# A change to a kernel

A Trainium2 kernel in Tile for eight cores. Each change is traced through the code before it is run; then its result is given, and at the end why.

## The inputs

From the reference program:

~~~python
kernel_name = 'mk_sandwich_d1_jaxref_r4_06d1b7'
~~~

The reference program's inputs, by name, type and shape, before any split over the cores:

~~~text
L0_attn_x: bfloat16 [8, 512, 256]
L0_attn_in_proj_w: bfloat16 [1024, 256]
L0_attn_conv_w: bfloat16 [512, 1, 4]
L0_attn_conv_b: bfloat16 [512]
L0_attn_x_proj_w: bfloat16 [33, 512]
L0_attn_dt_proj_w: bfloat16 [512, 1]
L0_attn_dt_proj_b: bfloat16 [512]
L0_attn_A_log: bfloat16 [512, 16]
L0_attn_D: bfloat16 [512]
L0_attn_out_proj_w: bfloat16 [256, 512]
L0_ffn_Wq: bfloat16 [16, 256, 64]
L0_ffn_Wk: bfloat16 [16, 256, 64]
L0_ffn_Wv: bfloat16 [16, 8, 256, 64]
L0_ffn_Wo: bfloat16 [16, 8, 64, 256]
L0_ffn_Wsel_v: bfloat16 [16, 8, 256]
L0_ffn_Wsel_o: bfloat16 [16, 8, 256]
L0_ffn_ln1_g: bfloat16 [256]
L0_ffn_ln1_b: bfloat16 [256]
L0_ffn_ln2_g: bfloat16 [256]
L0_ffn_ln2_b: bfloat16 [256]
L0_ffn_W1: bfloat16 [256, 1024]
L0_ffn_b1: bfloat16 [1024]
L0_ffn_W2: bfloat16 [1024, 256]
L0_ffn_b2: bfloat16 [256]
~~~

## The kernel

This version passes the check below.

~~~python
from contextlib import ExitStack
import numpy as np
import concourse.bass as bass
from concourse import mybir
BF = mybir.dt.bfloat16
F32 = mybir.dt.float32
F16 = mybir.dt.float16
FR = mybir.dt.float32r
I32 = mybir.dt.int32
A = mybir.ActivationFunctionType
O = mybir.AluOpType
AX = mybir.AxisListType
EPS = 1e-5
WVO = 9
A4K = 17
def input_shard_spec():
    return {"L0_attn_x": (("core_a", "core_b", "hbm"), None, None)}
def _tables():
    half = 16
    inv = 10000.0 ** (-np.arange(half, dtype=np.float32) / half)
    ang = np.arange(512, dtype=np.float32)[:, None] * inv[None, :].astype(np.float32)
    c, s = np.cos(ang).T, np.sin(ang).T
    cos = np.tile(np.stack([c, c], 1).reshape(32, 512), (4, 1))
    sin = np.tile(np.stack([-s, s], 1).reshape(32, 512), (4, 1))
    return np.stack([cos, sin], 1).astype(np.float16)
def kernel(tc, ins, outs):
    nc = tc.nc
    out = outs[0]
    I = {k.replace("L0_attn_", "").replace("L0_ffn_", "f_"): v for k, v in ins.items()}
    PSUM = bass.MemoryType.PSUM
    V, S, G, T, Y = nc.vector, nc.scalar, nc.gpsimd, nc.tensor, nc.sync
    E = mybir.EngineType
    cosin_d = nc.inline_tensor(_tables(), name="cosin")
    ident_d = nc.inline_tensor(np.eye(128, dtype=np.float32), name="ident32")
    c_dram = nc.dram_tensor("c_scratch", [16, 512], F32)
    a_dram = nc.dram_tensor("a_scratch", [16, 128, 4, 512], BF)
    g_dram = nc.dram_tensor("g_scratch", [128, 512], BF)
    def bcast_rows(ap, n):
        return ap.rearrange("(o d) -> o d", o=1).to_broadcast([128, n])
    top = ExitStack()
    cp = top.enter_context(tc.tile_pool(name="const", bufs=1))
    small = top.enter_context(tc.tile_pool(name="small", bufs=1))
    big = top.enter_context(tc.tile_pool(name="big", bufs=1))
    ms = ExitStack()
    mp = ms.enter_context(tc.tile_pool(name="mamba", bufs=1))
    rot = ms.enter_context(tc.tile_pool(name="rot", bufs=3))
    ysc = ExitStack()
    dbps = ms.enter_context(tc.tile_pool(name="dbps", bufs=4, space=PSUM))
    yps = ms.enter_context(tc.tile_pool(name="yps", bufs=1, space=PSUM))
    xt = mp.tile([128, 4, 256], BF, name="xt")
    w_in = mp.tile([128, 8, 256], BF, name="w_in")
    ident = cp.tile([128, 128], F32, name="ident")
    convw = cp.tile([128, 4, 4], BF, name="convw")
    vecs = cp.tile([128, 4, 4], BF, name="vecs")
    Alog = cp.tile([128, 4, 16], BF, name="Alog")
    w_xp = mp.tile([33, 512], BF, name="w_xp")
    lncol = cp.tile([128, 4], BF, name="lncol")
    w_out = mp.tile([128, 2, 512], BF, name="w_out")
    w_sel = mp.tile([128, 2, 256], BF, name="w_sel")
    identb = cp.tile([128, 128], BF, name="identb")
    identh = cp.tile([128, 128], F16, name="identh")
    identr = mp.tile([128, 128], FR, name="identr")
    mhalf = cp.tile([128, 4], F32, name="mhalf")
    epst = cp.tile([128, 1], F32, name="epst")
    dgc = rot.tile([128, 4, 128], BF, name="dgc", tag="y1", bufs=2)
    xs3 = rot.tile([128, 2, 512], F16, name="xs3", tag="hh", bufs=4)
    x1 = big.tile([128, 4, 256], F32, name="x1")
    xn2 = big.tile([128, 4, 256], F32, name="xn2")
    xh = big.tile([128, 2, 512], F16, name="xh")
    xl = big.tile([128, 2, 512], F16, name="xl")
    wselT = cp.tile([128, 2, 256], BF, name="wselT")
    w_inT = mp.tile([128, 2, 1024], BF, name="w_inT")
    w_xpT = mp.tile([128, 4, 33], BF, name="w_xpT")
    w_outT = mp.tile([128, 4, 256], FR, name="w_outT")
    st0 = small.tile([128, 4, 6], F32, name="st0")
    mv0 = small.tile([128, 4, 2], F32, name="mv0")
    xn0 = mp.tile([128, 4, 256], F32, name="xn0", tag="u")
    x0h = mp.tile([128, 2, 512], F16, name="x0h")
    x0l = mp.tile([128, 2, 512], F16, name="x0l")
    vecf = cp.tile([128, 4, 4], F32, name="vecf")
    convf = cp.tile([128, 4, 4], F32, name="convf")
    xc = mp.tile([128, 4, 512], F32, name="xc")
    xcs = mp.tile([128, 2, 4, 512], F16, name="xcs", tag="yg")
    xch, xcl = xcs[:, 0], xcs[:, 1]
    BCs = mp.tile([32, 512], F32, name="BCs")
    Bn = mp.tile([128, 4, 16], F32, name="Bn")
    sz = mp.tile([128, 4, 512], F32, name="sz")
    dt = mp.tile([128, 4, 512], F32, name="dt")
    Aneg = cp.tile([128, 4, 16], F32, name="Aneg")
    uT = mp.tile([128, 4, 512], FR, name="uT")
    def rstd(var_ap, n, name):
        ve = small.tile([128, n], F32, name=name + "_ve")
        rs = small.tile([128, n], F32, name=name + "_rs")
        V.tensor_scalar(ve[:], var_ap, EPS, None, O.add)
        G.tensor_tensor(rs[:], ve[:], mhalf[:, :n], O.pow)
        return rs
    def ln_one(src, name):
        st = small.tile([128, 6], F32, name=name + "_st")
        mv = small.tile([128, 2], F32, name=name + "_mv")
        V.bn_stats(st[:], src)
        V.bn_aggr(mv[:], st[:])
        return mv[:, 0:1], rstd(mv[:, 1:2], 1, name)[:, 0:1]
    def transp_group(srcs, dst, idt, dt_, copy, tag="db"):
        ps = (dbps if tag == "db" else yps).tile([128, 512], dt_, name="tp", tag=tag)
        n = srcs[0].shape[0]
        for i, s_ in enumerate(srcs):
            T.transpose(ps[:, i * n : i * n + n], s_, idt[:n, :n])
        copy(dst, ps[:, : n * len(srcs)])
    cpA = lambda d, s_: S.activation(d, s_, A.Copy)
    def w_in_group(k, half, tag):
        transp_group([w_in[:, half * 4 + m, k * 128 : k * 128 + 128] for m in range(4)],
                     w_inT[:, k, half * 512 : half * 512 + 512], identb, BF, cpA, tag)
    def in_proj(ps, m):
        i = 0
        for k in range(2):
            for src in (x0h, x0l):
                T.matmul(ps[:], w_inT[:, k, m * 128 : m * 128 + 128], src[:, k], start=i == 0, stop=i == 3)
                i += 1
    bcps = []
    def front():
        Y.dma_start(out=xt[:], in_=I["x"][0].rearrange("(t p) d -> p t d", p=128))
        S.dma_start(out=w_in[:, 0:4], in_=I["in_proj_w"][0:512, :].rearrange("(m p) k -> p m k", p=128))
        Y.dma_start(out=ident[:], in_=ident_d[:, :])
        with nc.allow_non_contiguous_dma(reason="small parameter vectors"):
            Y.dma_start(out=Alog[:], in_=I["A_log"].rearrange("(m p) n -> p m n", p=128))
            S.dma_start(out=w_in[:, 4:8], in_=I["in_proj_w"][512:1024, :].rearrange("(m p) k -> p m k", p=128))
            Y.dma_start(out=convw[:], in_=I["conv_w"].rearrange("(m p) o k -> p m (o k)", p=128))
            Y.dma_start(out=vecs[:, 0], in_=I["conv_b"].rearrange("(m p) -> p m", p=128))
            Y.dma_start(out=w_xp[:], in_=I["x_proj_w"][:, :])
            Y.dma_start(out=vecs[:, 1], in_=I["dt_proj_b"].rearrange("(m p) -> p m", p=128))
            Y.dma_start(out=vecs[:, 3], in_=I["dt_proj_w"].rearrange("(m p) o -> p (m o)", p=128))
            Y.dma_start(out=vecs[:, 2], in_=I["D"].rearrange("(m p) -> p m", p=128))
        S.preload_act_table_set("natural_log_exp_and_others")
        G.memset(mhalf[:], -0.5)
        G.memset(epst[:], EPS)
        for t in range(4):
            V.bn_stats(st0[:, t], xt[:, t])
        for t in range(4):
            V.bn_aggr(mv0[:, t], st0[:, t])
        G.tensor_copy(identb[:], ident[:])
        rs0 = small.tile([128, 4], F32, name="rs0")
        S.activation(rs0[:], mv0[:, :, 1], A.Ln, bias=epst[:])
        S.activation(rs0[:], rs0[:], A.Exp, scale=-0.5)
        S.activation(Aneg[:], Alog[:], A.Exp)
        S.preload_act_table_set("silu_and_others")
        G.tensor_copy(convf[:], convw[:])
        for k in range(4):
            G.tensor_scalar(dgc[:, k], ident[:], convf[:, 3, k : k + 1], None, O.mult)
        for k in range(2):
            w_in_group(k, 0, "db")
        for k in range(2):
            w_in_group(k, 1, f"yacc{k}")
        psx = yps.tile([128, 4, 64], BF, name="tpx", tag="yacc2")
        for m in range(4):
            T.transpose(psx[:, m, :33], w_xp[:, m * 128 : m * 128 + 128], identb[:33, :33])
        S.activation(w_xpT[:], psx[:, :, :33], A.Copy)
        G.tensor_copy(vecf[:], vecs[:])
        for t in range(4):
            V.tensor_scalar(xn0[:, t], xt[:, t], mv0[:, t, 0:1], rs0[:, t : t + 1], O.subtract, O.mult)
        for k in range(2):
            ps = dbps.tile([128, 512], F32, name="tp", tag="db")
            for t in range(4):
                T.transpose(ps[:, t * 128 : t * 128 + 128], xn0[:, t, k * 128 : k * 128 + 128], ident[:])
            S.activation(x0h[:, k], ps[:], A.Copy)
            V.tensor_tensor(x0l[:, k], ps[:], x0h[:, k], O.subtract)
        V.tensor_scalar(Aneg[:], Aneg[:], -1.0, None, O.mult)
        G.tensor_copy(identr[:], ident[:])
        xs, accs, zs = {}, {}, {}
        for m in (0, 3, 1, 2):
            xs[m] = dbps.tile([128, 512], F32, name="xs", tag="db")
            in_proj(xs[m], m)
        def z_proj(m):
            zs[m] = yps.tile([128, 512], F32, name="zp", tag=f"yacc{m}")
            in_proj(zs[m], 4 + m)
        def acc_init(m):
            accs[m] = rot.tile([128, 512], F32, name="acc", tag="dA", bufs=4)
            S.activation(accs[m][:], xs[m][:], A.Identity, bias=vecf[:, 0, m : m + 1], scale=convf[:, m, 3:4])
        def taps(m):
            for sft in (1, 2, 3):
                V.scalar_tensor_tensor(accs[m][:, sft:], xs[m][:, : 512 - sft], convf[:, m, 3 - sft : 4 - sft], accs[m][:, sft:], O.mult, O.add)
        def silu_x(m, src, bias, eng):
            S.activation(xch[:, m], src, A.Silu, bias=bias)
            S.activation(xc[:, m], src, A.Silu, bias=bias)
            eng.tensor_tensor(xcl[:, m], xc[:, m], xch[:, m], O.subtract)
        def x_dt(m):
            for src in (xch, xcl):
                T.matmul(dtr[:], w_xpT[:, m, 0:1].to_broadcast([128, 128]), src[:, m], start=m == 0 and src is xch, stop=m == 2 and src is xcl)
        def x_bc(m):
            for src in (xch, xcl):
                T.matmul(bcp[:], w_xpT[:, m, 1:33], src[:, m], start=m == 0 and src is xch, stop=m == 2 and src is xcl)
        def silu_z(m):
            S.activation(sz[:, m], zs[m][:], A.Silu)
        acc_init(0)
        taps(0)
        S.activation(xs3[:, 0], xs[3][:], A.Copy)
        acc_init(1)
        V.tensor_tensor(xs3[:, 1], xs[3][:], xs3[:, 0], O.subtract)
        z_proj(0)
        z_proj(1)
        acc_init(2)
        taps(1)
        silu_x(0, accs[0][:], 0.0, G)
        cv3 = yps.tile([128, 512], F32, name="cv3", tag="yacc3")
        for sft in range(4):
            for w in range(2):
                T.matmul(cv3[:, sft:], dgc[:, 3 - sft], xs3[:, w, : 512 - sft], start=sft == 0 and w == 0, stop=sft == 3 and w == 1)
        silu_z(0)
        z_proj(2)
        dtr = yps.tile([128, 512], F32, name="dtr", tag="yacc0")
        bcp = dbps.tile([32, 512], F32, name="bcp", tag="db")
        bcps.append(bcp)
        x_dt(0)
        x_bc(0)
        taps(2)
        silu_x(1, accs[1][:], 0.0, G)
        silu_x(3, cv3[:], vecf[:, 0, 3:4], G)
        z_proj(3)
        x_dt(1)
        x_bc(1)
        x_dt(3)
        silu_z(1)
        silu_x(2, accs[2][:], 0.0, V)
        x_dt(2)
        x_bc(3)
        x_bc(2)
        silu_z(2)
        silu_z(3)
        S.preload_act_table(A.Softplus)
        u = mp.tile([128, 4, 512], F32, name="u", tag="u")
        for m in range(4):
            S.activation(dt[:, m], dtr[:], A.Softplus, bias=vecf[:, 1, m : m + 1], scale=vecf[:, 3, m : m + 1])
        S.preload_act_table_set("natural_log_exp_and_others")
        return u
    def u_mul(u, m):
        (V if m < 2 else G).tensor_tensor(u[:, m], dt[:, m], xc[:, m], O.mult)
    def u_transp(u, m):
        ps = dbps.tile([128, 4, 128], F32, name="tp", tag="db")
        for t in range(4):
            T.transpose(ps[:, t], u[:, m, t * 128 : t * 128 + 128], ident[:])
        V.tensor_copy(uT[:, :, m * 128 : m * 128 + 128], ps[:])
    cosin = cp.tile([128, 2, 512], F16, name="cosin_t")
    wqg = big.tile([128, 2, 3, 2, 16, 32], BF, name="wqg")
    lnp = cp.tile([128, 2, 256], BF, name="lnp")
    wv = [cp.tile([128, 2, 2, 8, 64], BF, name=f"wv{i}", tag="wvo", bufs=WVO) for i in range(8)]
    loads = [lambda: Y.dma_start(out=w_out[:], in_=I["out_proj_w"].rearrange("(m p) k -> p m k", p=128))]
    for j, nm in enumerate(("f_Wsel_v", "f_Wsel_o")):
        loads.append(lambda j=j, nm=nm: Y.dma_start(out=w_sel[:, j], in_=I[nm].rearrange("h e d -> (h e) d")))
    loads.append(lambda: Y.dma_start(out=cosin[:], in_=cosin_d[:, :, :]))
    for j, nm in enumerate(("f_Wq", "f_Wk")):
        for k in range(2):
            for w in (0, 2):
                loads.append(lambda j=j, k=k, nm=nm, w=w: Y.dma_start(out=wqg[:, j, w, k], in_=I[nm][:, k * 128 : k * 128 + 128, w * 16 : w * 16 + 32].rearrange("h d p -> d h p")))
    for i in range(8):
        for h in range(2):
            for k in range(2):
                loads.append(lambda i=i, h=h, k=k: Y.dma_start(out=wv[i][:, h, k], in_=I["f_Wv"][2 * i + h, :, k * 128 : k * 128 + 128, :].rearrange("e d p -> d e p")))
    def small_loads():
        with nc.allow_non_contiguous_dma(reason="small parameter vectors"):
            for j, nm in enumerate(("f_ln1_g", "f_ln1_b")):
                Y.dma_start(out=lncol[:, 2 * j : 2 * j + 2], in_=I[nm].rearrange("(k p) -> p k", p=128))
        for j, nm in enumerate(("f_ln2_g", "f_ln2_b")):
            Y.dma_start(out=lnp[:, j], in_=bcast_rows(I[nm], 256))
    loads.append(small_loads)
    order = [(n, m) for n in range(12) for m in range(4)] + [(n, m) for m in range(4) for n in range(12, 16)]
    NS = len(order)
    yacc = []
    cbs, dgs, dAs, dbs, hhs, hcs = {}, {}, {}, {}, {}, {}
    first_use = {}
    for i, (n, m) in enumerate(order):
        first_use.setdefault(n, i)
    def load_cb(n):
        cbs[n] = rot.tile([128, 512], F32, name="cb", tag="cb", bufs=6)
        Y.dma_start(out=cbs[n][:], in_=c_dram[n : n + 1, :].to_broadcast([128, 512]))
    def mk_dg(n, t):
        if t == 0:
            dgs[n] = rot.tile([128, 4, 128], FR, name="dg", bufs=5)
        if n < 1:
            V.tensor_scalar(dgs[n][:, t], ident[:], Bn[:, t, n : n + 1], None, O.mult)
            return
        S.activation(dgs[n][:, t], ident[:], A.Copy, scale=Bn[:, t, n : n + 1])
    def mk_dA(i):
        n, m = order[i]
        dAs[i] = rot.tile([128, 512], F32, name="dA", tag="dA", bufs=4)
        S.activation(dAs[i][:], dt[:, m], A.Exp, scale=Aneg[:, m, n : n + 1])
    def mk_db(i):
        n, m = order[i]
        dbs[i] = dbps.tile([128, 512], F32, name="db", tag="db")
        for t in range(4):
            T.matmul(dbs[i][:, t * 128 : t * 128 + 128], uT[:, t, m * 128 : m * 128 + 128], dgs[n][:, t], start=True, stop=True)
    def scan(i):
        hhs[i] = rot.tile([128, 512], F32, name="hh", tag="hh", bufs=4)
        V.tensor_tensor_scan(hhs[i][:], dAs[i][:], dbs[i][:], 0.0, O.mult, O.add)
    def mulC(i, eng):
        hcs[i] = rot.tile([128, 512], FR, name="hc", bufs=8)
        eng.tensor_tensor(hcs[i][:], hhs[i][:], cbs[order[i][0]][:], O.mult)
    started, left = set(), {m: 16 for m in range(4)}
    def ysum(i):
        n, m = order[i]
        left[m] -= 1
        T.matmul(yacc[m][:], identr[:], hcs[i][:], start=m not in started, stop=left[m] == 0)
        started.add(m)
    yg = mp.tile([128, 4, 512], FR, name="yg", tag="yg")
    def gate_y(m):
        y1 = rot.tile([128, 512], F32, name="y1", tag="y1", bufs=2)
        V.scalar_tensor_tensor(y1[:], xc[:, m], vecf[:, 2, m : m + 1], yacc[m][:], O.mult, O.add)
        (V if m >= 2 else G).tensor_tensor(yg[:, m], y1[:], sz[:, m], O.mult)
    pieces = [(n, t) for n in range(16) for t in range(4)]
    LAG = 6
    with tc.manual_schedule(engines={E.PE, E.DVE, E.Activation, E.Pool, E.SP}):
        u = front()
        yacc += [yps.tile([128, 512], F32, name=f"yacc{m}", tag=f"yacc{m}") for m in range(4)]
        u_mul(u, 0)
        u_mul(u, 2)
        u_mul(u, 3)
        V.tensor_copy(BCs[:], bcps[0][:])
        u_mul(u, 1)
        Y.dma_start(out=c_dram[:, :], in_=BCs[16:32, :])
        for n in range(4):
            load_cb(n)
        u_transp(u, 0)
        bnp = dbps.tile([128, 4, 32], F32, name="bnp", tag="db")
        for t in range(4):
            T.transpose(bnp[:, t], BCs[:, t * 128 : t * 128 + 128], ident[:32, :32])
        V.tensor_copy(Bn[:], bnp[:, :, 0:16])
        for t in range(4):
            mk_dg(0, t)
        u_transp(u, 1)
        mk_dA(0)
        mk_db(0)
        mk_dA(1)
        pi = 4
        li = 0
        for i in range(NS + LAG):
            if i < NS:
                if i % 4 == 0 and i // 4 + 4 < 16:
                    load_cb(i // 4 + 4)
                while li < len(loads) and li < (i + 1) * 0.9:
                    loads[li]()
                    li += 1
                if i < 3:
                    mk_db(i + 1)
                    scan(i)
                    mulC(i, G)
                    if i < 2:
                        u_transp(u, i + 2)
                if i + 2 < NS:
                    for _ in range(2 if i < 4 else 1):
                        if pi < 64:
                            mk_dg(*pieces[pi])
                            pi += 1
                    if i >= 40 and pi < 64:
                        mk_dg(*pieces[pi])
                        pi += 1
                    mk_dA(i + 2)
                    if i >= 2:
                        mk_db(i + 2)
                if i >= 3:
                    scan(i)
                    mulC(i, V if i % 10 == 7 or i in (61, 63) else G)
            if i >= LAG:
                ysum(i - LAG)
            if i in (59, 63, 66):
                gate_y((59, 63, 66).index(i))
            if i == NS - 1:
                for half in range(2):
                    transp_group([w_out[:, half, m * 128 : m * 128 + 128] for m in range(4)], w_outT[:, :, half * 128 : half * 128 + 128], identb, BF, lambda d, s_: S.activation(d, s_.rearrange("p (m q) -> p m q", m=4), A.Copy))
            if i == NS + 1:
                for j in range(2):
                    transp_group([w_sel[:, j, k * 128 : k * 128 + 128] for k in range(2)], wselT[:, :, j * 128 : j * 128 + 128], identb, BF, lambda d, s_: S.activation(d, s_.rearrange("p (m q) -> p m q", m=2), A.Copy))
            if i == NS - 1:
                S.preload_act_table_set("natural_log_exp_and_others")
        gate_y(3)
    lncf = cp.tile([128, 4], F32, name="lncf")
    nm1 = cp.tile([128, 4], F32, name="nm1")
    def ln_stats(src, name):
        st = small.tile([128, 6], F32, name=name + "_st")
        V.bn_stats(st[:], src)
        return st
    def ln_var(st, name):
        mv = small.tile([128, 2], F32, name=name + "_mv")
        rs = small.tile([128, 1], F32, name=name + "_rs")
        V.bn_aggr(mv[:], st[:])
        S.activation(rs[:], mv[:, 1:2], A.Ln, bias=epst[:])
        S.activation(rs[:], rs[:], A.Exp, scale=-0.5)
        return mv[:, 0:1], rs[:]
    def ln_act(src, name):
        return ln_var(ln_stats(src, name), name)
    gv = big.tile([128, 4, 128], F32, name="gv")
    lgs0 = big.tile([128, 64, 8], F32, name="lgs0")
    go4 = big.tile([128, 4, 16, 4, 8], F16, name="go4")
    GT = {}
    def gates_mm(half, ps_pool, ps_tag, sb):
        lg = ps_pool.tile([128, 2, 32, 8], F32, name="lg", tag=ps_tag)
        for t2 in range(2):
            i = 0
            t = half * 2 + t2
            for k in range(2):
                for src in (xh, xl):
                    T.matmul(lg[:, t2].rearrange("p g e -> p (g e)"), src[:, k, t * 128 : t * 128 + 128], wselT[:, k], start=i == 0, stop=i == 3)
                    i += 1
        GT[half] = lg, sb
    def gates_copy(half, lgs=None):
        lg, sb = GT[half]
        lgs = sb("lgs") if lgs is None else lgs
        S.activation(lgs, lg[:].rearrange("p t g e -> p (t g) e"), A.Copy)
        GT[half] = lgs, sb
    def gates_sig(half):
        lgs, sb = GT[half]
        sg = sb("sg")
        S.activation(sg, lgs, A.Exp, scale=-1.0)
        S.activation(sg, sg, A.Ln, bias=1.0)
        S.activation(sg, sg, A.Exp, scale=-1.0)
        GT[half] = lgs, sg, sb
    def gates_dve(half):
        flat = lambda a: a.rearrange("p g e -> p (g e)")
        lgf, sg, sb = GT[half]
        eq, L2 = sb("eq"), sb("L2")
        m1 = small.tile([128, 64], F32, name="gm1", tag="gm1")
        m2 = small.tile([128, 64], F32, name="gm2", tag="gm2")
        V.tensor_reduce(m1[:], lgf, AX.X, O.max)
        yield
        V.tensor_tensor(eq, lgf, m1[:, :, None].to_broadcast([128, 64, 8]), O.is_ge)
        yield
        V.scalar_tensor_tensor(flat(L2), flat(eq), -1e30, flat(lgf), O.mult, O.add)
        yield
        V.tensor_reduce(m2[:], L2, AX.X, O.max)
        yield
        V.tensor_tensor(eq, lgf, m2[:, :, None].to_broadcast([128, 64, 8]), O.is_ge)
        yield
        eq4 = eq.rearrange("p (t g) e -> p t g e", t=2)
        sg4 = sg.rearrange("p (t g) e -> p t g e", t=2)
        V.tensor_tensor(gv[:, half * 2 : half * 2 + 2].rearrange("p t (g e) -> p t g e", e=8), eq4[:, :, 0:16], sg4[:, :, 0:16], O.mult)
        for t2 in range(2):
            G.tensor_tensor(eq4[:, t2, 16:32], eq4[:, t2, 16:32], sg4[:, t2, 16:32], O.mult)
            G.tensor_copy(go4[:, half * 2 + t2], eq4[:, t2, 16:32, None, :].to_broadcast([128, 16, 4, 8]))
    M = {}
    def mid_p(t, ms_):
        if 0 in ms_:
            M[t, "op"] = dbps.tile([128, 256], F32, name="op", tag="db")
        for m in ms_:
            T.matmul(M[t, "op"][:], yg[:, m, t * 128 : t * 128 + 128], w_outT[:, m], start=m == 0, stop=m == 3)
    def ln_pair(srcs, name, between=lambda: None):
        sts = [ln_stats(s_, f"{name}{i}") for i, s_ in enumerate(srcs)]
        mv = small.tile([128, 2, 2], F32, name=name + "_mv")
        rs = small.tile([128, 2], F32, name=name + "_rs")
        for i in range(2):
            V.bn_aggr(mv[:, i], sts[i][:])
        between()
        S.activation(rs[:], mv[:, :, 1], A.Ln, bias=epst[:])
        S.activation(rs[:], rs[:], A.Exp, scale=-0.5)
        return mv, rs
    def mid_x1(h, mv, rs):
        for i in range(2):
            t = 2 * h + i
            V.scalar_tensor_tensor(x1[:, t], M[t, "op"][:], rs[:, i : i + 1], xt[:, t], O.mult, O.add)
        G.tensor_tensor(nm1[:, 2 * h : 2 * h + 2], mv[:, :, 0], rs[:], O.mult)
    def mid_norm(h, mv, rs):
        nmr = small.tile([128, 1], F32, name=f"nmr{h}")
        V.tensor_scalar(nmr[:], mv[:, 0, 0:1], rs[:, 0:1], -1.0, O.mult, O.mult)
        S.activation(xn2[:, 2 * h], x1[:, 2 * h], A.Identity, bias=nmr[:], scale=rs[:, 0:1])
        V.tensor_scalar(xn2[:, 2 * h + 1], x1[:, 2 * h + 1], mv[:, 1, 0:1], rs[:, 1:2], O.subtract, O.mult)
    def mid_T(t):
        M[t, "tp"] = yps.tile([128, 2, 128], F32, name=f"xT{t}", tag=f"yacc{t}")
        for k in range(2):
            T.transpose(M[t, "tp"][:, k], xn2[:, t, k * 128 : k * 128 + 128], ident[:])
    def mid_h(t):
        S.activation(xh[:, :, t * 128 : t * 128 + 128], M[t, "tp"][:], A.Copy)
    def mid_l(t):
        V.tensor_tensor(xl[:, :, t * 128 : t * 128 + 128], M[t, "tp"][:], xh[:, :, t * 128 : t * 128 + 128], O.subtract)
    with tc.manual_schedule(engines={E.PE, E.DVE, E.Activation, E.Pool}):
        for t in range(4):
            mid_p(t, range(3))
        for t in range(4):
            mid_p(t, (3,))
        for j in (1, 0):
            for k in range(2):
                G.tensor_copy(wqg[:, j, 1, k].rearrange("p h (q two) -> p h two q", two=2), wqg[:, j, 0, k].rearrange("p h (two q) -> p h two q", two=2))
        a0 = ln_pair([M[t, "op"][:] for t in (0, 1)], "ln1a")
        a1 = ln_pair([M[t, "op"][:] for t in (2, 3)], "ln1b")
        mid_x1(0, *a0)
        b0 = ln_pair([x1[:, t] for t in (0, 1)], "ln2a")
        mid_x1(1, *a1)
        mid_norm(0, *b0)
        mid_T(1)
        mid_T(0)
        b1 = ln_pair([x1[:, t] for t in (2, 3)], "ln2b", lambda: mid_h(1))
        mid_h(0)
        mid_l(1)
        mid_norm(1, *b1)
        mid_l(0)
        gates_mm(0, dbps, "db", None)
        mid_T(3)
        mid_T(2)
        gates_copy(0, lgs0[:])
        mid_h(3)
        mid_h(2)
        mid_l(3)
        mid_l(2)
        G.tensor_copy(lncf[:], lncol[:])
        G.tensor_copy(identh[:], ident[:])
    ms.close()
    es = ExitStack()
    ap_ = es.enter_context(tc.tile_pool(name="attn", bufs=1, reuse_waits="tile"))
    goT = ap_.tile([128, 4, 512], F16, name="goT")
    vv = ap_.tile([128, 4, 16, 64], F16, name="vv")
    ones = ap_.tile([128, 32], BF, name="ones")
    G.memset(ones[:], 1.0)
    amax = ap_.tile([128, 4], F32, name="amax")
    okb = ap_.tile([128, 4], BF, name="okb")
    okc = ap_.tile([1, 1], I32, name="okc")
    att = [ap_.tile([128, 4, 512], BF, name=f"att{h}", tag="a4k", bufs=A4K) for h in range(16)]
    v2s, v1s, pbs = ExitStack(), ExitStack(), ExitStack()
    obp = es.enter_context(tc.tile_pool(name="obp", bufs=6, reuse_waits="tile"))
    pA = v2s.enter_context(tc.tile_pool(name="psA", bufs=4, space=PSUM, side="right", reuse_waits="tile"))
    v2 = v2s.enter_context(tc.tile_pool(name="vfin", bufs=2, side="right", reuse_waits="tile"))
    pB = pbs.enter_context(tc.tile_pool(name="psB", bufs=2, space=PSUM, reuse_waits="tile"))
    vr = v1s.enter_context(tc.tile_pool(name="vrot", bufs=2, reuse_waits="tile"))
    QK = vr.tile([128, 2, 2, 4, 512], F16, name="QK", bufs=1)
    def gate_bufs():
        pair = v2.tile([128, 1024], F32, name="pair", tag="gV", bufs=3)
        def get(nm):
            if nm in ("eq", "L2"):
                o = 512 if nm == "L2" else 0
                return pair[:, o : o + 512].rearrange("p (g e) -> p g e", e=8)
            return v2.tile([128, 64, 8], F32, name=nm, tag="gS")[:]
        return get
    abs_ = {}
    def qk_group(j, g):
        ab = vr.tile([128, 2, 512], F16, name="ab", tag="ab", bufs=3)
        abs_[j, g] = ab
        for w in (1, 2):
            ps = pA.tile([128, 512], F32, name="qr", tag="A")
            for k in range(2):
                T.matmul(ps[:], wqg[:, j, w, k, g * 4 : g * 4 + 4].rearrange("p h q -> p (h q)"), xh[:, k], start=k == 0, stop=k == 1)
            S.activation(ab[:, 0] if w < 2 else QK[:, j, 1, g], ps[:], A.Copy)
            if w == 1:
                pair = ab[:].rearrange("(a two) w s -> two a w s", two=2)
                for d0 in range(2):
                    Y.dma_start(out=pair[d0, :, 1], in_=pair[1 - d0, :, 0])
    def rope(j, g):
        ab = abs_[j, g]
        V.tensor_tensor(ab[:], ab[:], cosin[:], O.mult)
        V.tensor_tensor(QK[:, j, 0, g], ab[:, 0], ab[:, 1], O.add)
    def scores(g, t):
        pss = [pB.tile([128, 2, 512], F32, name="sc", tag="B") for _ in range(2)]
        for part in range(2):
            for hj in range(4):
                r = hj * 32
                T.matmul(pss[hj // 2][:, hj % 2], QK[r : r + 32, 1, part, g, t * 128 : t * 128 + 128], QK[r : r + 32, 0, part, g], start=part == 0, stop=part == 1, tile_position=(r, 0))
        for hj in range(4):
            S.activation(att[g * 4 + hj][:, t], pss[hj // 2][:, hj % 2], A.Exp, scale=0.125)
    def go_transp(g):
        ps = pA.tile([128, 512], F16, name="gt", tag="A")
        for t in range(4):
            T.transpose(ps[:, t * 128 : t * 128 + 128], go4[:, t, g * 4 : g * 4 + 4].rearrange("p h r e -> p (h r e)"), identh[:])
        S.activation(goT[:, g], ps[:], A.Copy)
    def rowsum(g):
        rp = pA.tile([128, 512], F32, name="rsum", tag="A")
        for t in range(4):
            for j in range(4):
                T.matmul(rp[j * 32 : j * 32 + 32], ones[:], att[g * 4 + j][:, t], start=t == 0, stop=t == 3, tile_position=(0, j * 32))
        lr = vr.tile([128, 512], F32, name="lr", tag="lr", bufs=1)
        rr = vr.tile([128, 512], F32, name="rr", tag="rr", bufs=1)
        gr = vr.tile([128, 512], BF, name="gr")
        S.activation(lr[:], rp[:], A.Ln)
        S.activation(rr[:], lr[:], A.Exp, scale=-1.0)
        V.tensor_reduce(amax[:, g : g + 1], lr[:], AX.X, O.max, apply_absolute_value=True)
        G.tensor_tensor(gr[:], rr[:], goT[:, g], O.mult)
        store_gates(g, gr)
    def softmax_with_max():
        with tc.For_i(0, 4) as g:
            qg = v2.tile([128, 2, 2, 512], F16, name="qg", tag="gV", bufs=3)
            V.tensor_copy(qg[:], QK[:, :, :, bass.ds(g, 1)].rearrange("p j w o s -> p j w (o s)"))
            for hj in range(4):
                r = hj * 32
                aT = v2.tile([128, 4, 512], BF, name="aT", tag="gV", bufs=3)
                for st in range(4):
                    ps = pA.tile([128, 512], F32, name="nat", tag="A")
                    for part in range(2):
                        T.matmul(ps[:], qg[r : r + 32, 0, part, st * 128 : st * 128 + 128], qg[r : r + 32, 1, part], start=part == 0, stop=part == 1, tile_position=(r, 0))
                    mx = vr.tile([128, 2], F32, name="mx")
                    V.tensor_reduce(mx[:, 0:1], ps[:], AX.X, O.max)
                    V.tensor_scalar(mx[:, 0:1], mx[:, 0:1], -0.125, None, O.mult)
                    ex = vr.tile([128, 512], F32, name="ex", tag="lr", bufs=1)
                    S.activation(ex[:], ps[:], A.Exp, bias=mx[:, 0:1], scale=0.125, accum_out=mx[:, 1:2])
                    V.reciprocal(mx[:, 1:2], mx[:, 1:2])
                    en = vr.tile([128, 512], BF, name="en", tag="gr")
                    V.tensor_scalar(en[:], ex[:], mx[:, 1:2], None, O.mult)
                    tp = pA.tile([128, 4, 128], BF, name="exT", tag="A")
                    for t in range(4):
                        T.transpose(tp[:, t], en[:, t * 128 : t * 128 + 128], identb[:])
                    V.tensor_copy(aT[:, :, st * 128 : st * 128 + 128], tp[:])
                Y.dma_start(out=a_dram[bass.ds(g * 4 + hj, 1)].rearrange("o p t s -> p (o t) s"), in_=aT[:])
        for h in range(16):
            Y.dma_start(out=att[h][:], in_=a_dram[h])
        for g in range(4):
            gr = vr.tile([128, 512], BF, name="gr")
            V.tensor_copy(gr[:], goT[:, g])
            store_gates(g, gr)
    def store_gates(g, gr):
        for j in range(4):
            Y.dma_start(out=g_dram[(g * 4 + j) * 8 : (g * 4 + j) * 8 + 8, :], in_=gr[j * 32 : j * 32 + 8, :])
    gVs, gSs = {}, {}
    def vhead(q, t, hj):
        if hj == 0:
            gVs[q, t] = v2.tile([128, 4, 8, 64], F16, name="gV", tag="gV", bufs=3)
        ps = pA.tile([128, 512], F32, name="vp", tag="A")
        h = q * 4 + hj
        for k in range(2):
            T.matmul(ps[:], xh[:, k, t * 128 : t * 128 + 128], wv[h // 2][:, h % 2, k].rearrange("p e q -> p (e q)"), start=k == 0, stop=k == 1)
        V.tensor_tensor(gVs[q, t][:, hj], ps[:].rearrange("p (e q) -> p e q", q=64), gv[:, t, h * 8 : h * 8 + 8, None].to_broadcast([128, 8, 64]), O.mult)
    def vfold(q, t):
        gV = gVs[q, t]
        gS = v2.tile([128, 4, 4, 64], F16, name="gS", tag="gS")
        gSs[q, t] = gS
        G.tensor_tensor(gS[:].rearrange("p h e q -> p h (e q)"), gV[:, :, 0:4].rearrange("p h e q -> p h (e q)"), gV[:, :, 4:8].rearrange("p h e q -> p h (e q)"), O.add)
    def vsum(q, t):
        gS = gSs[q, t]
        V.tensor_tensor(gS[:, :, 0:2], gS[:, :, 0:2], gS[:, :, 2:4], O.add)
        (V if q == 3 and t == 3 else G).tensor_tensor(vv[:, t, q * 4 : q * 4 + 4], gS[:, :, 0], gS[:, :, 1], O.add)
    wo = []
    def load_wo(i):
        w = cp.tile([128, 8, 256], BF, name=f"wo{i}", tag="wvo", bufs=WVO)
        for h in range(2):
            Y.dma_start(out=w[h * 64 : h * 64 + 64], in_=I["f_Wo"][2 * i + h].rearrange("e p d -> p e d"))
        wo.append(w)
    gbs = {}
    def load_gb(i, ehs=(0, 1)):
        for eh in ehs:
            if (i, eh) not in gbs:
                gbs[i, eh] = ap_.tile([128, 4, 512], BF, name="gb", tag="a4k", bufs=A4K)
            for h in range(2):
                r0 = (2 * i + h) * 8 + eh * 4
                Y.dma_start(out=gbs[i, eh][h * 64 : h * 64 + 64], in_=g_dram[r0 : r0 + 4, :].rearrange("(o e) s -> o e s", o=1).to_broadcast([64, 4, 512]))
    quads = [(q, t) for q in range(4) for t in range(4)]
    su = [(g, t) for g in range(4) for t in range(4)]
    si = 0
    def next_scores():
        nonlocal si
        g, t = su[si]
        si += 1
        scores(g, t)
    def after_quad(i):
        vfold(*quads[i])
        if i >= 1:
            vsum(*quads[i - 1])
    ogs, obs = {}, {}
    def attv(i, pool, tag):
        op = pool.tile([128, 512], F32, name="ot", tag=tag)
        for t in range(4):
            for h in range(2):
                T.matmul(op[h * 64 : h * 64 + 64], vv[:, t, 2 * i + h], att[2 * i + h][:, t], start=t == 0, stop=t == 3, tile_position=(0, h * 64))
        obs[i] = obp.tile([128, 512], BF, name="ob")
        S.activation(obs[i][:], op[:], A.Copy)
    def gate_o(i):
        for eh in range(2):
            og = ogs[i, eh] = gbs[i, eh]
            V.tensor_tensor(og[:], obs[i][:, None, :].to_broadcast([128, 4, 512]), og[:], O.mult)
    with tc.manual_schedule(engines={E.PE, E.DVE, E.Activation, E.Pool, E.SP}):
        load_wo(0)
        GT[0] = lgs0[:], gate_bufs()
        gates_sig(0)
        qk_group(1, 0)
        qk_group(0, 0)
        for _ in gates_dve(0):
            pass
        gates_mm(1, pA, "A", gate_bufs())
        qk_at = {5: (1, 1), 8: (0, 1), 17: (1, 2), 20: (0, 2), 28: (1, 3), 31: (0, 3)}
        score_at = [round(6 + 2.95 * k) for k in range(16)]
        got_at = {13: 0, 19: 1, 31: 2, 44: 3}
        rs_at = {18: 0, 30: 1, 42: 2, 52: 3}
        wo_at = {17: (1, 2), 33: (3, 4), 49: (5, 6)}
        for v in range(60):
            i, hj = divmod(v, 4)
            while si < 16 and score_at[si] <= v:
                next_scores()
            if v in qk_at:
                qk_group(*qk_at[v])
            vhead(*quads[i], hj)
            if v - 5 in qk_at:
                rope(*qk_at[v - 5])
            if hj == 3:
                after_quad(i)
            if v in (1, 2):
                rope(2 - v, 0)
            if v == 0:
                gates_copy(1)
                gates_sig(1)
            if v == 1:
                late_gates = gates_dve(1)
            if 1 <= v <= 6:
                next(late_gates, None)
            if v in got_at:
                go_transp(got_at[v])
            if v in rs_at:
                rowsum(rs_at[v])
            for i_ in wo_at.get(v, ()):
                load_wo(i_)
            if v in (21, 25, 33, 37):
                t = (21, 25, 33, 37).index(v)
                G.tensor_scalar(x1[:, t], x1[:, t], nm1[:, t : t + 1], None, O.subtract)
            if v == 46:
                load_gb(0, (0,))
            if v == 54:
                V.tensor_scalar(okb[:], amax[:], 60.0, None, O.is_le)
            if v == 57:
                pk = pA.tile([1, 4], F32, name="pk", tag="A")
                T.matmul(pk[:], ones[:, 0:1], okb[:], start=True, stop=True)
                with nc.allow_low_precision(reason="a count up to 512"):
                    V.tensor_reduce(okc[:], pk[:], AX.X, O.add)
    pbs.close()
    okv = nc.values_load(okc[0:1, 0:1], min_val=0, max_val=512)
    with tc.If(okv < 512):
        softmax_with_max()
        load_gb(0, (0,))
    v1s.close()
    S.preload_act_table_set("natural_log_exp_and_others")
    pO = es.enter_context(tc.tile_pool(name="psO", bufs=1, space=PSUM, reuse_waits="tile"))
    oacc = [pO.tile([128, 256], F32, name=f"oacc{t}") for t in range(4)]
    with tc.manual_schedule(engines={E.PE, E.DVE, E.Activation, E.Pool, E.SP}):
        attv(0, pA, "A")
        vhead(*quads[15], 0)
        vhead(*quads[15], 1)
        vhead(*quads[15], 2)
        vhead(*quads[15], 3)
        after_quad(15)
        load_gb(0, (1,))
        attv(1, pA, "A")
        gate_o(0)
        load_gb(1)
        load_wo(7)
        attv(2, pA, "A")
        attv(3, pA, "A")
        vsum(*quads[15])
        gate_o(1)
        load_gb(2)
    v2s.close()
    fp = es.enter_context(tc.tile_pool(name="ffn", bufs=1, reuse_waits="tile"))
    fr = es.enter_context(tc.tile_pool(name="frot", bufs=2, reuse_waits="tile"))
    pX = es.enter_context(tc.tile_pool(name="psX", bufs=4, space=PSUM, reuse_waits="tile"))
    w1 = fp.tile([128, 2, 1024], BF, name="w1")
    w2 = fp.tile([128, 8, 256], BF, name="w2")
    b1row = fp.tile([128, 2, 128], BF, name="b1row")
    pick = fp.tile([128, 4, 128], BF, name="pick")
    G.tensor_copy(pick[:], ident[:, 0:4, None].to_broadcast([128, 4, 128]))
    b2row = fp.tile([128, 256], BF, name="b2row")
    onesrow = fp.tile([128, 128], BF, name="onesrow")
    G.memset(onesrow[:], 1.0)
    G.memset(b1row[:], 0.0)
    G.memset(b2row[:], 0.0)
    mine = [fp.tile([128, 256], BF, name=f"mine{t}") for t in range(4)]
    every = [fp.tile([128, 8, 256], BF, name=f"every{t}") for t in range(4)]
    parts = [(0, 0, 128), (1, 0, 128), (2, 0, 128), (3, 0, 64), (3, 64, 128)]
    def outp(i, t):
        for e in range(8):
            T.matmul(oacc[t][:], ogs[i, e // 4][:, e % 4, t * 128 : t * 128 + 128], wo[i][:, e], start=i == 0 and e == 0, stop=False)
    sTs, h1s, yps_ = {}, {}, {}
    def residual(t):
        for k in range(2):
            for w, src in enumerate((xh, xl)):
                T.matmul(oacc[t][:, k * 128 : k * 128 + 128], src[:, k, t * 128 : t * 128 + 128], identh[:], start=False, stop=k == 1 and w == 1)
    sns = {}
    def tail_norm(t):
        mu, rs = ln_act(oacc[t][:], f"ln3{t}")
        sns[t] = fr.tile([128, 256], F32, name="sn")
        V.tensor_scalar(sns[t][:], oacc[t][:], mu, rs, O.subtract, O.mult)
    def tail_T(t):
        sn = sns[t]
        tp = pX.tile([128, 2, 128], F32, name="tp", tag="X")
        sTs[t] = fr.tile([128, 2, 128], F16, name="sT")
        for k in range(2):
            T.transpose(tp[:, k], sn[:, k * 128 : k * 128 + 128], ident[:])
        for k in range(2):
            if k:
                V.tensor_scalar(sTs[t][:, k], tp[:, k], lncf[:, k : k + 1], lncf[:, 2 + k : 3 + k], O.mult, O.add)
            else:
                S.activation(sTs[t][:, k], tp[:, k], A.Identity, scale=lncf[:, k : k + 1], bias=lncf[:, 2 + k : 3 + k])
    def tail_up(t):
        h1s[t] = fr.tile([128, 8, 128], F16, name="h1")
        for half in range(2):
            ps = pX.tile([128, 4, 128], F32, name="h1p", tag="X")
            T.matmul(ps[:].rearrange("p f s -> p (f s)"), b1row[:, half], pick[:].rearrange("p f s -> p (f s)"), start=True, stop=False)
            for f in range(4):
                ff = half * 4 + f
                for k in range(2):
                    T.matmul(ps[:, f], w1[:, k, ff * 128 : ff * 128 + 128], sTs[t][:, k], start=False, stop=f == 3 and k == 1)
            if half:
                V.tensor_scalar(h1s[t][:, 4:8], ps[:], 0.0, None, O.max)
            else:
                S.activation(h1s[t][:, 0:4], ps[:], A.Relu)
    def tail_down_a(t):
        ps = yps_[t] = pX.tile([128, 256], F32, name="y2", tag="X")
        T.matmul(ps[:], onesrow[:], b2row[:], start=True, stop=False)
        for k in range(2):
            T.matmul(ps[:, k * 128 : k * 128 + 128], sTs[t][:, k], identh[:], start=False, stop=False)
        for f in range(4):
            T.matmul(ps[:], h1s[t][:, f], w2[:, f], start=False, stop=False)
    def tail_down_b(t):
        ps = yps_[t]
        for f in range(4, 8):
            T.matmul(ps[:], h1s[t][:, f], w2[:, f], start=False, stop=f == 7)
        mu, rs = ln_act(ps[:], f"ln4{t}")
        yo = fr.tile([128, 256], F32, name="yo")
        V.scalar_tensor_tensor(yo[:], ps[:], mu, lnp[:, 0], O.subtract, O.mult)
        V.scalar_tensor_tensor(yo[:], yo[:], rs, lnp[:, 1], O.mult, O.add)
        st = ln_stats(yo[:], f"ln5{t}")
        mv = small.tile([128, 2], F32, name=f"ln5{t}_mv")
        rs5 = small.tile([128, 1], F32, name=f"ln5{t}_rs")
        V.bn_aggr(mv[:], st[:])
        S.activation(rs5[:], mv[:, 1:2], A.Ln, bias=epst[:])
        S.activation(rs5[:], rs5[:], A.Exp, scale=-0.5)
        V.tensor_scalar(yo[:], yo[:], mv[:, 0:1], None, O.subtract)
        V.scalar_tensor_tensor(mine[t][:], yo[:], rs5[:], x1[:, t], O.mult, O.add)
    def tail_down(t):
        tail_down_a(t)
        tail_down_b(t)
    SPLIT = 4
    with tc.collective(replica_groups=[list(range(8))], shared_outs=[every[t][lo:hi] for t, lo, hi in parts], sems=5) as cc:
        def collect(p):
            t, lo, hi = parts[p]
            cc.wait_inc(cc.sems[p], 16, acquire=[every[t][lo:hi]])
        def send(p):
            t, lo, hi = parts[p]
            cc.remote_dma_broadcast_einops(every[t][lo:hi], mine[t][lo:hi], remote_sem=cc.sems[p], repeat="R p f -> S p R f")
        def last(t, part):
            units = [(i, e) for i in range(SPLIT, 8) for e in range(8)]
            cut = len(units) // 2
            for i, e in units[:cut] if part == 0 else units[cut:]:
                T.matmul(oacc[t][:], ogs[i, e // 4][:, e % 4, t * 128 : t * 128 + 128], wo[i][:, e], start=False, stop=False)
            if part:
                residual(t)
        with tc.manual_schedule(engines={E.PE, E.SP}):
            for i in range(SPLIT):
                for t in range(4):
                    outp(i, t)
                if i == 0:
                    attv(4, pX, "X")
                    attv(5, pX, "X")
                    gate_o(2)
                    load_gb(3)
                    gate_o(3)
                    load_gb(4)
                    load_gb(5)
                    attv(6, pX, "X")
                    attv(7, pX, "X")
                    gate_o(4)
                    load_gb(6)
                    load_gb(7)
                    for i2 in (5, 6, 7):
                        gate_o(i2)
                    Y.dma_start(out=b1row[0:4], in_=I["f_b1"].rearrange("(h k p) -> k h p", h=2, k=4))
                    Y.dma_start(out=b2row[0:1], in_=I["f_b2"].rearrange("(o f) -> o f", o=1))
                    Y.dma_start(out=w1[:], in_=I["f_W1"].rearrange("(k p) f -> p k f", p=128))
                    Y.dma_start(out=w2[:], in_=I["f_W2"].rearrange("(k p) f -> p k f", p=128))
            last(0, 0)
            last(0, 1)
            tail_norm(0)
            last(1, 0)
            tail_T(0)
            last(1, 1)
            tail_norm(1)
            tail_up(0)
            last(2, 0)
            tail_down(0)
            send(0)
            tail_T(1)
            last(2, 1)
            tail_norm(2)
            tail_up(1)
            last(3, 0)
            tail_down(1)
            send(1)
            tail_T(2)
            last(3, 1)
            tail_norm(3)
            tail_up(2)
            tail_down_a(2)
            tail_T(3)
            tail_down_b(2)
            collect(0)
            send(2)
            tail_up(3)
            tail_down(3)
            collect(1)
            send(3)
            send(4)
            collect(2)
            collect(3)
            collect(4)
    for p, (t, lo, hi) in enumerate(parts):
        (Y if p % 2 else S).dma_start(out=out[:, t * 128 + lo : t * 128 + hi, :].rearrange("r p d -> p r d"), in_=every[t][lo:hi])
    es.close()
    top.close()
~~~

## The check

Each version is built for the chip and then run in the instruction-level simulator with its race detector on. The run must end, and the outputs must be finite and agree with the reference within bounds. A version can fail by a data race, a semaphore race, a deadlock, NaN or inf, wrong values, a read of memory that it has not written, or a refusal by the build. The simulator fills memory that was never written with NaN and refuses most reads of bytes that still belong to an earlier tile. Tile gives a tile its slot at its first write; tiles of one tag take their slots in the order in which the code first writes them, while other ready work may be reordered; a deadlock over slots is found when the kernel is built.

## Change 1, to the kernel above

~~~diff
--- before.py
+++ after.py
@@ -285,6 +285,7 @@
     def mk_db(i):
         n, m = order[i]
         dbs[i] = dbps.tile([128, 512], F32, name="db", tag="db")
+        T.matmul(dbs[i][:], identr[:], uT[:, 0], start=True, stop=True)
         for t in range(4):
             T.matmul(dbs[i][:, t * 128 : t * 128 + 128], uT[:, t, m * 128 : m * 128 + 128], dgs[n][:, t], start=True, stop=True)
     def scan(i):
~~~

### Trace

1. The diff has one hunk, in `mk_db`. After `dbs[i] = dbps.tile([128, 512], F32, name="db", tag="db")` it adds `T.matmul(dbs[i][:], identr[:], uT[:, 0], start=True, stop=True)`. The output is one db slot, 2048 bytes per partition, one bank. The stationary operand is `identr` [128,128] FR. The moving operand is `uT[:, 0]`, [128,512] FR. No pool, tag, semaphore or loop bound is altered.

2. Is the added matmul legal? 512 fp32 columns fill one bank, and the Trainium skill's PSUM page limits one matmul output to one bank. Both operands are FR with contraction over 128 partitions. `ysum` issues the same shape and dtypes with `identr[:]` and `hcs[i][:]`. `identr` is written in `front()` by `G.tensor_copy(identr[:], ident[:])`, earlier in the trace, so Tile gives that dependency a wait. Legality closes.

3. Does the extra write corrupt the db result? The four matmuls that follow each carry `start=True, stop=True` and cover columns 0-127, 128-255, 256-383 and 384-511. Per the skill's PSUM page, a `first_mm` matmul clears the bank's bits and overwrites its own output. Later `first_mm` writes clear bits but not data, so all 512 columns end with the intended values, and anything the added matmul left is replaced. The skill has matmuls complete in program order, so the overwrite comes last. Values survive in PSUM.

4. Does the slot wait change? The first write of each db tile is now the added matmul, still on PE and at the same place in the code. The number and order of db tiles are unchanged: four slots, one tile per `mk_db`. Slot rotation is as before.

5. Who writes the bytes of `uT[:, 0]`? The only writer is `V.tensor_copy(uT[:, :, m * 128 : m * 128 + 128], ps[:])` in `u_transp(u, m)`. Each call fills 128 columns of every t plane. All 512 columns of plane 0 therefore need `u_transp` for m = 0, 1, 2 and 3. The original reads took only `uT[:, t, m * 128 : m * 128 + 128]`, the m of the current step.

6. First trips by hand. Before the loop the code runs `u_transp(u, 0)`, then `mk_dg(0, t)`, then `u_transp(u, 1)`, `mk_dA(0)`, `mk_db(0)`. At `mk_db(0)` columns 0-255 of `uT[:, 0]` are written and columns 256-511 are not. At i = 0 the loop runs `mk_db(1)`, scan, mulC, and only then `u_transp(u, 2)`. So `mk_db(1)` also lacks columns 256-511. At i = 1, `mk_db(2)` precedes `u_transp(u, 3)` and lacks 384-511. At i = 2, `mk_db(3)` is the first call with all four pieces present. Middle and last trips, such as `mk_db(30)` and `mk_db(63)`, read a full plane.

7. Could scheduling put the later copies before the first read? The block is `tc.manual_schedule` with PE and DVE among its engines, so code order stands on each. Tile also derives a dependency only from accesses traced so far. For the copies of `u_transp(u, 2)` and `u_transp(u, 3)`, the traced relation to `mk_db(0)` is write-after-read, which makes those copies wait for the matmul. No schedule fills the columns first.

8. Could the unwritten half hold something harmless? `uT` is `mp.tile([128, 4, 512], FR, name="uT")`, with its own tag in a bufs=1 pool opened at the kernel's start. `u` and `xn0` share tag "u" and `yg` and `xcs` share tag "yg", but nothing printed shares with `uT`. No memset of `uT` appears. Those bytes were never written, and the simulator has them as NaN.

9. Does the write-after-read form a cycle? `mk_db(0)` waits only for copies of m = 0 and 1, `dgs[0]` and a db slot. The later copies wait for it. Nothing runs backwards, so no deadlock.

10. Weighing: the added matmul in `mk_db(0)` reads columns 256-511 of `uT[:, 0]` before any writer, on every schedule. The NaN products land in PSUM and are overwritten by step 3, so the final output would be finite. What is met first is the read itself, with NaN on the way as the second description of the same event. The forecast is a read of never-written memory at the first `mk_db`.

Verdict before the run: it reads memory that it has not written, or goes out of bounds (chance of passing: 5 in 100).

### Result

The version read memory that it had not written, or went out of bounds.

~~~text
concourse.bass_interp.WorkerFailure: Worker process crashed during simulation: 1 (exit code 1), 2 (exit code 1), 3 (exit code 1), 4 (exit code 1), 5 (exit code 1), 6 (exit code 1), 7 (exit code 1), 8 (exit code 1)
Worker 1 raised RuntimeError: Attempt to read data for sbuf tensor uT_154 (id: 45) accessed memory that's partially uninitialized
(The other workers' errors are in this exception's `raised`, and on stderr.)
~~~

## Trying a fix

Steps 5 and 6 found this fault: the message's sbuf tensor `uT_154`, "partially uninitialized", is `uT`, whose columns 256-511 of plane 0 are unwritten at `mk_db(0)`. The full-bank matmul needs 512 written columns; `dgs[n]`, wholly read by every `mk_db` already, supplies them.

~~~diff
--- before.py
+++ after.py
@@ -286,5 +286,5 @@
         n, m = order[i]
         dbs[i] = dbps.tile([128, 512], F32, name="db", tag="db")
-        T.matmul(dbs[i][:], identr[:], uT[:, 0], start=True, stop=True)
+        T.matmul(dbs[i][:], identr[:], dgs[n][:].rearrange("p t q -> p (t q)"), start=True, stop=True)
         for t in range(4):
             T.matmul(dbs[i][:, t * 128 : t * 128 + 128], uT[:, t, m * 128 : m * 128 + 128], dgs[n][:, t], start=True, stop=True)
~~~

All four `mk_dg(0, t)` precede `mk_db(0)`, and later calls already read all four pieces of their `dgs[n]`, so all 4 x 128 = 512 columns are written. Both operands stay FR, the output stays one bank, and the four matmuls still overwrite it. No tile, slot or byte is added, and PE remains the last reader of each dg slot. A hidden second fault seems unlikely. Chance of passing: 94 in 100.

The patched version passed the check.

The run confirms that reading `dgs[n]` in place of `uT[:, 0]` passes the check; the patched version was not run on a chip. The patch cures the fault and keeps a full-bank matmul with `identr`. It gives up the `uT` operand and the added matmul's freedom to start before all four pieces of `dgs[n]` are written. Moving `u_transp(u, 2)` and `u_transp(u, 3)` before `mk_db(0)` is another place to mend, not run.

## Why change 1 failed

The deciding rule comes from the check: a `T.matmul`'s read of memory that was never written is refused, even if its result is later overwritten. Before the change each `mk_db` read of `uT` only `uT[:, t, m * 128 : m * 128 + 128]`, the columns that `u_transp(u, m)` had already filled.

On a chip the values would survive: the four following `start=True` matmuls overwrite all 512 columns, and the Trainium skill's PSUM page says a `first_mm` matmul overwrites its output and matmuls complete in program order. By that argument only the checker objects (not run).

The trace in hindsight. The forecast was right, by the right cause; steps 5 and 6 decided it, and they hold.

Read against the code, step 9's "waits only" leaves out `identr`, whose wait step 2 names; its copy stands earlier in `front()`, so there is still no cycle. Step 8's claim that the bytes hold NaN rests on the stated fill rule. Step 10's "NaN products" was not reached, since the read itself was refused. The result settles that the read is met first. Step 3's overwriting of the bank is supported by the patched version, which keeps an extra matmul into the same bank, with another moving operand, and its four successors.

To carry over. When an added instruction reads a wider slice of a buffer that is filled piece by piece, list the writers of the whole slice that stand before its first execution, even if its result is later overwritten.
